# Ordering the attention-output split against the output projection over the last head groups

A Trainium2 kernel in raw Bass, reviewed for correctness before it was run.

## The reference

~~~python
import numpy as np
import jax
import jax.numpy as jnp
def _softmax(x, axis=-1):
    return jax.nn.softmax(x, axis=axis)
def _gelu(x):
    return jax.nn.gelu(x, approximate=True)
def _silu(x):
    return jax.nn.silu(x)
def _sigmoid(x):
    return jax.nn.sigmoid(x)
def _layernorm(x, axis=-1, eps=1e-05):
    m = jnp.mean(x, axis=axis, keepdims=True)
    v = jnp.var(x, axis=axis, keepdims=True)
    return (x - m) / jnp.sqrt(v + eps)
def _scatter_add(tgt, idx, src, axis=0):
    return tgt.at[idx].add(src)
def _segment_sum(src, seg, n):
    return jax.ops.segment_sum(src, seg, n)
kernel_name = 'mk_adaln_d1_jaxref_r8_a32c88'
def setup_inputs(seed: int=0):
    np.random.seed(seed)
    _w = jnp.asarray
    def _L0_attn_setup():
        import jax, jax.numpy as jnp
        import numpy as np
        HIDDEN = 512
        N_HEADS = 32
        KV_HEADS = 8
        HEAD_DIM = 128
        LOW_RANK = 64
        TOP_K_ROPE = 32
        ROPE_THETA = 10000.0
        B, S = (2, 256)
        GROUPS = N_HEADS // KV_HEADS
        _half = HEAD_DIM // 2
        _m = np.ones(_half, dtype=bool)
        _m[:TOP_K_ROPE] = False
        _m = np.concatenate([_m, _m])
        NOPE_MASK = np.tile(_m, KV_HEADS)
        ROPE_IDX = jnp.asarray(np.where(~NOPE_MASK)[0])
        NOPE_IDX = jnp.asarray(np.where(NOPE_MASK)[0])
        R_DIM = int((~NOPE_MASK).sum())
        C_DIM = LOW_RANK * KV_HEADS
        def _rope_tables(seq_len, dtype):
            inv_freq = 1.0 / ROPE_THETA ** (np.arange(0, HEAD_DIM, 2, dtype=np.float32) / HEAD_DIM)
            pos = np.arange(seq_len, dtype=np.float32)
            freqs = np.outer(pos, inv_freq)
            emb = np.concatenate([freqs, freqs], axis=-1)
            return (jnp.asarray(np.cos(emb), dtype), jnp.asarray(np.sin(emb), dtype))
        def _rotate_half(x):
            x1, x2 = (x[..., :HEAD_DIM // 2], x[..., HEAD_DIM // 2:])
            return jnp.concatenate([-x2, x1], axis=-1)
        key = jax.random.key(seed)
        ks = jax.random.split(key, 7)
        s = 0.02
        return {'hidden_states': jax.random.normal(ks[0], (B, S, HIDDEN), jnp.float32), 'Wq': jax.random.normal(ks[1], (N_HEADS * HEAD_DIM, HIDDEN), jnp.float32) * s, 'Wkr': jax.random.normal(ks[2], (R_DIM, HIDDEN), jnp.float32) * s, 'Wdk': jax.random.normal(ks[3], (C_DIM, HIDDEN), jnp.float32) * s, 'Wupk': jax.random.normal(ks[4], (KV_HEADS * HEAD_DIM - R_DIM, C_DIM), jnp.float32) * s, 'Wupv': jax.random.normal(ks[5], (KV_HEADS * HEAD_DIM, C_DIM), jnp.float32) * s, 'Wo': jax.random.normal(ks[6], (HIDDEN, N_HEADS * HEAD_DIM), jnp.float32) * s}
    _L0_attn_in = _L0_attn_setup()
    def _L0_ffn_setup():
        import jax, jax.numpy as jnp
        import numpy as np
        K_TOP = 8
        key = jax.random.key(seed)
        k1, k2, k3 = jax.random.split(key, 3)
        B, S, H, E = (4, 512, 512, 64)
        hidden_states = jax.random.normal(k1, (B, S, H), dtype=jnp.float32)
        router_weight = jax.random.normal(k2, (E, H), dtype=jnp.float32)
        router_bias = jnp.zeros((E,), dtype=jnp.float32)
        expert_bias = jax.random.normal(k3, (E, H), dtype=jnp.float32) * 0.1
        return {'hidden_states': hidden_states, 'router_weight': router_weight, 'router_bias': router_bias, 'expert_bias': expert_bias}
    _L0_ffn_in = _L0_ffn_setup()
    _L0_c = _w((lambda *s: np.random.randn(*s).astype(np.float32) * 0.05)(4, 512))
    _L0_wmod = _w((lambda *s: np.random.randn(*s).astype(np.float32) * 0.05)(512, 6 * 512) * 512 ** (-0.5))
    _d = {'L0_attn_hidden_states': _L0_attn_in['hidden_states'], 'L0_attn_Wq': _L0_attn_in['Wq'], 'L0_attn_Wkr': _L0_attn_in['Wkr'], 'L0_attn_Wdk': _L0_attn_in['Wdk'], 'L0_attn_Wupk': _L0_attn_in['Wupk'], 'L0_attn_Wupv': _L0_attn_in['Wupv'], 'L0_attn_Wo': _L0_attn_in['Wo'], 'L0_ffn_router_weight': _L0_ffn_in['router_weight'], 'L0_ffn_router_bias': _L0_ffn_in['router_bias'], 'L0_ffn_expert_bias': _L0_ffn_in['expert_bias'], 'L0_c': _L0_c, 'L0_wmod': _L0_wmod}
    _x0 = _d['L0_attn_hidden_states']
    _d['L0_attn_hidden_states'] = jax.random.normal(jax.random.fold_in(jax.random.key(seed), 1), (4, 512, 512), dtype=_x0.dtype)
    del _x0
    return _d
def reference(L0_attn_hidden_states, L0_attn_Wq, L0_attn_Wkr, L0_attn_Wdk, L0_attn_Wupk, L0_attn_Wupv, L0_attn_Wo, L0_ffn_router_weight, L0_ffn_router_bias, L0_ffn_expert_bias, L0_c, L0_wmod):
    def _L0_attn_ref(hidden_states, Wq, Wkr, Wdk, Wupk, Wupv, Wo):
        import jax, jax.numpy as jnp
        import numpy as np
        HIDDEN = 512
        N_HEADS = 32
        KV_HEADS = 8
        HEAD_DIM = 128
        LOW_RANK = 64
        TOP_K_ROPE = 32
        ROPE_THETA = 10000.0
        B, S = (2, 256)
        GROUPS = N_HEADS // KV_HEADS
        _half = HEAD_DIM // 2
        _m = np.ones(_half, dtype=bool)
        _m[:TOP_K_ROPE] = False
        _m = np.concatenate([_m, _m])
        NOPE_MASK = np.tile(_m, KV_HEADS)
        ROPE_IDX = jnp.asarray(np.where(~NOPE_MASK)[0])
        NOPE_IDX = jnp.asarray(np.where(NOPE_MASK)[0])
        R_DIM = int((~NOPE_MASK).sum())
        C_DIM = LOW_RANK * KV_HEADS
        def _rope_tables(seq_len, dtype):
            inv_freq = 1.0 / ROPE_THETA ** (np.arange(0, HEAD_DIM, 2, dtype=np.float32) / HEAD_DIM)
            pos = np.arange(seq_len, dtype=np.float32)
            freqs = np.outer(pos, inv_freq)
            emb = np.concatenate([freqs, freqs], axis=-1)
            return (jnp.asarray(np.cos(emb), dtype), jnp.asarray(np.sin(emb), dtype))
        def _rotate_half(x):
            x1, x2 = (x[..., :HEAD_DIM // 2], x[..., HEAD_DIM // 2:])
            return jnp.concatenate([-x2, x1], axis=-1)
        bsz, q_len, _ = hidden_states.shape
        dt = hidden_states.dtype
        q = (hidden_states @ Wq.T).reshape(bsz, q_len, N_HEADS, HEAD_DIM).transpose(0, 2, 1, 3)
        k_r0 = hidden_states @ Wkr.T
        key_flat = jnp.zeros((bsz, q_len, KV_HEADS * HEAD_DIM), dt).at[..., ROPE_IDX].set(k_r0)
        k = key_flat.reshape(bsz, q_len, KV_HEADS, HEAD_DIM).transpose(0, 2, 1, 3)
        cos, sin = _rope_tables(q_len, dt)
        cos, sin = (cos[None, None], sin[None, None])
        q = q * cos + _rotate_half(q) * sin
        k = k * cos + _rotate_half(k) * sin
        k_r = k.transpose(0, 2, 1, 3).reshape(bsz, q_len, KV_HEADS * HEAD_DIM)[..., ROPE_IDX]
        c_kv = hidden_states @ Wdk.T
        k_c = c_kv @ Wupk.T
        v = (c_kv @ Wupv.T).reshape(bsz, q_len, KV_HEADS, HEAD_DIM).transpose(0, 2, 1, 3)
        key_full = jnp.zeros((bsz, q_len, KV_HEADS * HEAD_DIM), dt).at[..., NOPE_IDX].set(k_c).at[..., ROPE_IDX].set(k_r)
        k = key_full.reshape(bsz, q_len, KV_HEADS, HEAD_DIM).transpose(0, 2, 1, 3)
        k = jnp.repeat(k, GROUPS, axis=1)
        v = jnp.repeat(v, GROUPS, axis=1)
        scale = 1.0 / jnp.sqrt(jnp.asarray(HEAD_DIM, dt))
        scores = jnp.einsum('bhqd,bhkd->bhqk', q, k) * scale
        causal = jnp.tril(jnp.ones((q_len, q_len), bool))
        scores = jnp.where(causal[None, None], scores, jnp.asarray(-1000000000.0, dt))
        attn = jax.nn.softmax(scores, axis=-1)
        out = jnp.einsum('bhqk,bhkd->bhqd', attn, v)
        out = out.transpose(0, 2, 1, 3).reshape(bsz, q_len, N_HEADS * HEAD_DIM)
        return out @ Wo.T
    def _L0_ffn_ref(hidden_states, router_weight, router_bias, expert_bias):
        import jax, jax.numpy as jnp
        import numpy as np
        K_TOP = 8
        B, S, H = hidden_states.shape
        E = router_weight.shape[0]
        T = B * S
        flat = hidden_states.reshape(T, H)
        logits = jnp.einsum('th,eh->te', flat, router_weight) + router_bias
        scores = jax.nn.softmax(logits, axis=-1)
        topk_w, topk_idx = jax.lax.top_k(scores, K_TOP)
        w_sum = topk_w.sum(axis=-1, keepdims=True)
        w_dense = jnp.zeros((T, E), dtype=scores.dtype).at[jnp.arange(T)[:, None], topk_idx].add(topk_w)
        bias_mix = jnp.einsum('te,eh->th', w_dense, expert_bias)
        out = flat * w_sum + bias_mix
        return out.reshape(B, S, H)
    x = L0_attn_hidden_states
    mod = (_silu(L0_c) @ L0_wmod).reshape(L0_c.shape[0], 6, 1, -1)
    sa, ca, ga, sb, cb, gb = (mod[:, 0], mod[:, 1], mod[:, 2], mod[:, 3], mod[:, 4], mod[:, 5])
    ga = (2 * (ga >= 0) - 1) * jnp.maximum(jnp.abs(ga), 0.25)
    gb = (2 * (gb >= 0) - 1) * jnp.maximum(jnp.abs(gb), 0.25)
    h = _layernorm(x, axis=-1) * (1 + ca) + sa
    x = x + ga * _L0_attn_ref(h, L0_attn_Wq, L0_attn_Wkr, L0_attn_Wdk, L0_attn_Wupk, L0_attn_Wupv, L0_attn_Wo)
    h = _layernorm(x, axis=-1) * (1 + cb) + sb
    x = x + gb * _L0_ffn_ref(h, L0_ffn_router_weight, L0_ffn_router_bias, L0_ffn_expert_bias)
    return x
_drawn_inputs = setup_inputs
def setup_inputs(seed=0):
    import zlib
    import numpy as np
    out = dict(_drawn_inputs(seed))
    spreads = {'L0_ffn_router_bias': (0.0, 2.0)}
    factors = {'L0_attn_Wq': 8.0,
     'L0_attn_Wkr': 8.0,
     'L0_attn_Wdk': 7.543,
     'L0_attn_Wupk': 8.0,
     'L0_attn_Wupv': 7.451,
     'L0_attn_Wo': 7.397,
     'L0_ffn_router_weight': 60.347,
     'L0_ffn_expert_bias': 59.908}
    for name, (base, spread) in spreads.items():
        noise = np.random.default_rng([zlib.crc32(name.encode()), seed]).standard_normal(out[name].shape)
        drawn = base * np.exp(spread * noise) if base else spread * noise
        out[name] = jnp.asarray(drawn.astype(out[name].dtype))
    for name, factor in factors.items():
        out[name] = (out[name] * factor).astype(out[name].dtype)
    return out
~~~

## The kernel before

This version failed with a data race:

~~~text
RaceCondition: Single-core race (core 0)
WRITE(OT_hi_76) without proper synchronization with prior op READ(OT_hi_76) which is PE instruction #7251, but this WRITE is only synchronized with PE instructions through #7248.
Prior Instruction I-15104 :  PE Matmult out=[dt.float32@bank_o0_set:[[512, 128], [1, 512]]] in=[dt.float32r@wo_hi_74_set:[[2048, 128], [1, 512]], dt.float32r@OT_hi_76_set:[[512, 128], [1, 128]]] start_tensor_calc=False stop_tensor_calc=False tile_size=(128, 128) tile_position=(0, 0) 
Current Instruction I-6095 : ACT Activation wait:S[pe_pv]>=126 out=[dt.float32r@OT_hi_76_set:[[512, 128], [32, 4], [128, 4], [1, 32]]] in=[dt.float32@bank_pv_set:[[512, 128], [1, 512]], 0, 1, 0] func=ActivationFunctionType.Copy  update:S[act_o]++1
~~~

Parts that the change does not touch are left out, as marked.

~~~python
from contextlib import ExitStack
import numpy as np
import concourse.bass as bass
from concourse import mybir
F32 = mybir.dt.float32
F32R = mybir.dt.float32r
ALU = mybir.AluOpType
ACT = mybir.ActivationFunctionType
P = 128
BATCH, SEQ, HID = 4, 512, 512
HEADS, KV, HD = 32, 8, 128
GROUP = HEADS // KV
LOW = 64
ROPE_HALF = 32
EXPERTS = 64
CH = HID // P
QT = SEQ // P
TILES = BATCH * QT
UNITS = KV * BATCH
ALL = UNITS * GROUP
SHARED = BATCH - 1
STEPS = SHARED * GROUP
AGAIN = KV * SHARED
NOPE = HD - 2 * ROPE_HALF
KVC = NOPE + HD
CAUSAL = P * QT * (QT + 1) // 2
SCALE = 1.0 / float(np.sqrt(np.float32(HD)))
EPS = 1e-5
MASKED = -1e30
LOWEST = -3e38
CHUNKS = ["wo0", "wo1", "wo2", "wo3", "wk", "wq0", "wv", "wq1", "wq2", "wq3"]
CHUNK_STEP = {0: [0], 1: [1], 2: [2], 3: [3], 5: [4], 6: [5], 7: [6], 8: [7], 9: [8], 10: [9]}
HALVES = [(3, 2), (1, 0)]
FIRST_CHUNKS = CHUNKS[4:]
FIRST = len(FIRST_CHUNKS)
SUB = 32
SUBS = P // SUB
BY_PE = ALL - 1
FFN_FROM = (AGAIN - SHARED + 1) * GROUP + 3
FFN_EVERY = 2
EARLY_TILES = SHARED * QT
KEY_ORDER = [0, 1, 3, 2]
KEY_OFFSET = {0: 0, 1: 512, 3: 896, 2: 1024}
T_PARTS = [("s3", [0]), ("s2", [1, 3]), ("s1", [2])]
QUERY_ORDER = [3, 2, 1, 0]
COMBINED = KV // 2 * CH
COMBINE_BANKS = ["s3", "s2"] * (COMBINED // 2 - 1) + ["s3", "o1"]
MOD_READ = [1, 2, 4, 7, 8, 10]
MOD_DONE = [1, 2, 6, 7, 8, 12]
# ... lines 50 to 73 left out
def build(nc, A, out):
    ctx = ExitStack()
    with ctx:
        F_RING, W_RING = 5, 4
# ... lines 78 to 114 left out
        OT = [whole.take(f"OT_{p}", [P, SEQ], F32R) for p in ("hi", "lo")]
        PT_hi = whole.take("PT_hi", [P, CAUSAL], F32R)
        PT = [PT_hi, whole.take("PT_lo", [P, CAUSAL], F32R)]
# ... lines 118 to 179 left out
        ve = whole.take("ve", [P, TILES])
        rstd = whole.take("rstd", [P, TILES])
        power = whole.take("power", [P, TILES])
        assert whole.at <= nc.sbuf_usable_end
        under_qT1 = Region(qT1_at)
        gate_a = under_qT1.take("gate_a", [BATCH, HID])
        gate_b = under_qT1.take("gate_b", [BATCH, HID])
        wmod = []
        for j, at in enumerate((hi_start + 2 * hT_bytes, lo_start + 2 * hT_bytes,
                                hi_start + 3 * hT_bytes, lo_start + 3 * hT_bytes)):
            wmod.append(Region(at).take(f"wmod{j}", [P, CH, HID]))
        wmod += wmod[0:2]
        bank = {n: ctx.enter_context(nc.psum_tensor(f"bank_{n}", [P, 512], F32))
                for n in ("s3", "s2", "s1", "pv", "o0", "o1", "o2", "o3")}
        score_bank = {3: bank["s3"][:, 0:512], 2: bank["s2"][:, 0:384], 1: bank["s1"][:, 0:256],
                      0: bank["s1"][:, 256:384]}
        wc_d = nc.dram_tensor("wc_scratch", [KV, P, CH, KVC], F32).ap()
        split_d = {n: nc.dram_tensor(f"split_{n}", [KV, 2, P, HID], F32).ap() for n in CHUNKS}
        vblocks_d = [nc.dram_tensor(f"vblocks{i}", [P, SEQ], F32).ap() for i in range(2)]
        v_raw = kv_raw[:].rearrange("p (i k a) -> p k i a", i=SUBS, a=SUB)
        v_parts = [[w[:].rearrange("p k (i a) -> p k i a", a=SUB) for w in ws] for ws in v]
        blocks_d = [nc.dram_tensor(f"blocks{i}", [P, CAUSAL], F32).ap() for i in range(2)]
        mod_d = nc.dram_tensor("mod_scratch", [4, BATCH, HID], F32).ap()
        wc_rows = wc_d.rearrange("g p c k -> (g p) (c k)")
        x_tiles = A["x"].rearrange("(b j p) n -> b p j n", p=P, j=QT)
        x_rows = A["x"].rearrange("(i p) n -> i p n", p=P)
        out_rows = out.rearrange("(i p) n -> i p n", p=P)
        wmod_v = A["wmod"].rearrange("(c p) (j n) -> j p c n", p=P, n=HID)
        LAST_UNIT = UNITS - 1
        def q_bank(t):
            return bank["pv" if t < 3 else "s3"]
        def kv_bank(u):
            return bank["o3" if u == 0 else "s2"]
        def pv_bank(t):
            return bank["pv" if moved(t) else "s3"]
        def heads_out(t):
            return [w[:] for w in (OT if moved(t) else OT_end)]
        def row(t, qt):
            return probs[:, q_offset(qt):q_offset(qt + 1)]
        def moved(t):
            return t < BY_PE
        def queries(ap, t):
            return ap.rearrange("p (i q a) -> p i q a", i=SUBS, a=SUB) if moved(t) else ap
        def queries_in_order(ap, t):
            return ap.rearrange("p (q i a) -> p i q a", i=SUBS, a=SUB) if moved(t) else ap
        def wup_rows(i):
            return wc_d[2 * (i // CH):2 * (i // CH) + 2, :, i % CH, :].rearrange("g p k -> p g k")
        def chunk_target(name):
            n = int(name[2]) if name[-1].isdigit() else 0
            flat = {"wo": lambda w: wo[w][:, n, :],
                    "wq": lambda w: wq[w][:, n].rearrange("p c d -> p (c d)"),
                    "wk": lambda w: wk[w][:].rearrange("p c d -> p (c d)"),
                    "wv": lambda w: wv[w][:].rearrange("p c d -> p (c d)")}[name[:2]]
            return flat(0), flat(1)
        def sem(name):
            return ctx.enter_context(nc.semaphore(name))
        d_ident, d_const, d_c, d_wdk = sem("d_ident"), sem("d_const"), sem("d_c"), sem("d_wdk")
        d_x = [sem(f"d_x{b}") for b in range(BATCH)]
        d_wmod = [sem(f"d_wmod{j}") for j in range(6)]
        d_wup = [sem(f"d_wup{i}") for i in range(2)]
        d_wc = [sem(f"d_wc{i}") for i in range(4)]
        d_mod = [sem(f"d_mod{i}") for i in range(2)]
        d_w = [sem(f"d_w{i}") for i in range(2)]
        d_ws = {n: sem(f"d_ws_{n}") for n in CHUNKS}
        d_wl = {n: sem(f"d_wl_{n}") for n in CHUNKS}
        d_tw = [sem(f"d_tw{i}") for i in range(2)]
        d_tr = [sem(f"d_tr{i}") for i in range(2)]
        d_vw = [sem(f"d_vw{i}") for i in range(2)]
        d_vr = [sem(f"d_vr{i}") for i in range(2)]
        d_xin, d_xend, d_router = sem("d_xin"), sem("d_xend"), sem("d_router")
        d_rows = [sem(f"d_rows{b}") for b in range(BATCH)]
        d_out = [sem(f"d_out{i}") for i in range(F_RING)]
        pe_mod, pe_comb, pe_xt, pe_modT = sem("pe_mod"), sem("pe_comb"), sem("pe_xt"), sem("pe_modT")
        act_pro, act_comb, act_h = sem("act_pro"), sem("act_comb"), sem("act_h")
        dve_pro, dve_mod, dve_ln, dve_xn, dve_h = (sem("dve_pro"), sem("dve_mod"), sem("dve_ln"), sem("dve_xn"),
                                                   sem("dve_h"))
        pool_ln, pool_h = sem("pool_ln"), sem("pool_h")
        split_w, split_lo = sem("split_w"), sem("split_lo")
        SILU, POWER, ROT_CLEAR, HALF, MODT = 3, 4, 5, 6, 7
        dve_tp, pool_t = sem("dve_tp"), sem("pool_t")
        pe_s, pe_qp, pe_pv = sem("pe_s"), sem("pe_qp"), sem("pe_pv")
        act_t, act_exp, act_norm, act_q, act_o = (sem("act_t"), sem("act_exp"), sem("act_norm"), sem("act_q"),
                                                  sem("act_o"))
        dve_s, dve_ri, dve_r, dve_o = (sem("dve_s"), sem("dve_ri"),
                                                      sem("dve_r"), sem("dve_o"))
        pool_a, pool_q = sem("pool_a"), sem("pool_q")
        pe_t, act_e, dve_e = sem("pe_t"), sem("act_e"), sem("dve_e")
        pe_v, pe_k, pe_op = sem("pe_v"), sem("pe_k"), sem("pe_op")
        act_v, act_k = sem("act_v"), sem("act_k")
        dve_vt, dve_v, dve_kr, dve_y = sem("dve_vt"), sem("dve_v"), sem("dve_kr"), sem("dve_y")
        pool_ka, pool_k = sem("pool_ka"), sem("pool_k")
        act_w, pool_w = sem("act_w"), sem("pool_w")
        (gated, residual, x1, stat, aggregated, with_eps, root, normed, scaled, shifted, transposed, h2T_copy, logits_done,
         bias, minus_max, exp_done, top_done, replaced, chosen, weighed, wT, wT_copy, mix_done, mixed, gated2,
         out_done) = (sem(f"f_{n}") for n in (
             "gated", "residual", "x1", "stat", "aggregated", "with_eps", "root", "normed", "scaled", "shifted", "transposed",
             "h2T", "logits", "bias", "minus_max", "exp", "top", "replaced", "chosen", "weighed", "wT", "wT_copy",
             "mix", "mixed", "gated2", "out"))
        dve_end = sem("dve_end")
        def score_read(t, qt):
            return QT * (t + 1) - qt
        def pieces(t):
            g, k = divmod(t, STEPS)
            return [(g, i) for i in CHUNK_STEP.get(k, []) if g < KV and (i < 4 or g + 1 < KV)]
        def reader(name):
            if name == "wk":
                return pe_k, lambda u: u + 1
            if name == "wv":
                return pe_v, lambda u: u + 1
            if name[:2] == "wq":
                return pe_qp, lambda u: GROUP * u + int(name[2]) + 1
            return pe_pv, lambda u: GROUP * u + int(name[2]) + 2
        def again(t):
            found = []
            for u in range(AGAIN, UNITS):
                found += [(f"wq{h}", u) for h in range(GROUP) if t == GROUP * u + h - 6]
                found += [(f"wo{h}", u) for h in range(GROUP) if t == GROUP * (u - 1) + h + 3]
                found += [("wk", u)] if t == GROUP * (u - 2) + 1 else []
                found += [("wv", u)] if t == GROUP * (u - 2) + 3 else []
            return found
        def ffn_tile(t):
            n, rest = divmod(t - FFN_FROM, FFN_EVERY)
            return n if rest == 0 and 0 <= n < EARLY_TILES + 4 else None
        def early(i):
            return i if i < EARLY_TILES else -1
        def tensor_program(pe):
            def modulation(j):
                ps = bank["o0" if j % 2 == 0 else "o1"]
                pe.wait_ge(dve_pro, SILU)
                pe.wait_ge(d_wmod[j], 16)
                if j >= 2:
                    pe.wait_ge(dve_mod, MOD_READ[j - 2])
                for c in range(CH):
                    mm = pe.matmul(ps[0:BATCH, :], c_silu[:, c, :], wmod[j][:, c, :], start=(c == 0), stop=(c == CH - 1))
                mm.then_inc(pe_mod, 1)
            def transpose_modulation():
                pe.wait_ge(dve_mod, MOD_DONE[1])
                pe.wait_ge(d_ident, 16)
                for j in range(2):
                    for c in range(CH):
                        o = (j * CH + c) * BATCH
                        mm = pe.transpose(bank["pv"][:, o:o + BATCH], modrow[:, j, c * P:(c + 1) * P],
                                          ident[0:BATCH, 0:BATCH])
                mm.then_inc(pe_modT, 1)
            def transpose_h(n):
                b, c = n // CH, n % CH
                ps = bank["s1" if n % 2 == 0 else "o2"]
                pe.wait_ge(dve_xn, b + 1)
                if n >= 2:
                    pe.wait_ge(dve_h, n - 1)
                for j in range(QT):
                    mm = pe.transpose(ps[:, j * P:(j + 1) * P], y[:, QT * b + j, c * P:(c + 1) * P], ident[:])
                mm.then_inc(pe_xt, 1)
            def combine(i):
                n, c = i // CH, i % CH
                ps = bank[COMBINE_BANKS[i]]
                if c == 0:
                    pe.wait_ge(split_lo, n + 2)
                if i >= 2:
                    pe.wait_ge(act_comb, i - 1)
                for m in range(CH):
                    for k, (down, up) in enumerate(passes(wdk, (wup_hi, wup_lo[n % 2]))):
                        mm = pe.matmul(ps[:, 0:2 * KVC], down[:, m, c * P:(c + 1) * P], up[:, m, :],
                                       start=(m == 0 and k == 0), stop=(m == CH - 1 and k == 2))
                mm.then_inc(pe_comb, 1)
            def wait_weights(u, name):
                g, b = place(u)
                if u >= AGAIN:
                    pe.wait_ge(d_wl[name], 32 * (g + 1))
                elif b == 0:
                    i = CHUNKS.index(name)
                    pe.wait_ge(pool_w, chunk_event(g if i < 4 else g - 1, i) + 1)
            def q_proj(t):
                (g, b), h = place(t // GROUP), t % GROUP
                if t > 0:
# ... lines 355 to 358 left out
                for c in range(CH):
                    for n, (w, x) in enumerate(passes(wq, hT)):
                        mm = pe.matmul(q_bank(t)[:], w[:, h, c, :], x[:, b * CH + c, :],
                                       start=(c == 0 and n == 0), stop=(c == CH - 1 and n == 2))
                mm.then_inc(pe_qp, 1)
            def k_proj(u):
                if u > 0:
                    pe.wait_ge(dve_s, score_read(GROUP * (u - 1) + 1, 2))
                wait_weights(u, "wk")
                b = place(u)[1]
                for c in range(CH):
                    for n, (w, x) in enumerate(passes(wk, hT)):
                        mm = pe.matmul(kv_bank(u)[:], w[:, c, :], x[:, b * CH + c, :],
                                       start=(c == 0 and n == 0), stop=(c == CH - 1 and n == 2))
                mm.then_inc(pe_k, 1)
            def v_proj(u):
                pe.wait_ge(dve_kr, u + 1)
                if u > 0:
                    pe.wait_ge(dve_s, score_read(GROUP * (u - 1) + 3, 2))
                wait_weights(u, "wv")
                b = place(u)[1]
                for c in range(CH):
                    for n, (w, x) in enumerate(passes(wv, hT)):
                        mm = pe.matmul(kv_bank(u)[:], w[:, c, :], x[:, b * CH + c, :],
                                       start=(c == 0 and n == 0), stop=(c == CH - 1 and n == 2))
                mm.then_inc(pe_v, 1)
            def scores(t, tiles):
                if tiles[0] == QUERY_ORDER[0]:
                    pe.wait_ge(pool_q, t + 1)
                    if t % GROUP == 0:
                        pe.wait_ge(pool_k, t // GROUP + 1)
                    if t > 0:
                        pe.wait_ge(dve_s, score_read(t - 1, 0))
                    if t >= 2:
                        pe.wait_ge(dve_r, min(t + 2, ALL))
                u, h = t // GROUP, t % GROUP
                for qt in tiles:
                    if qt == 2 and h == 2 and u + 1 < UNITS:
                        pe.wait_ge(dve_kr, u + 2)
                    if qt == 2 and h == 0 and u > 0:
                        pe.wait_ge(dve_vt, u + 1)
                    for n, (q, k) in enumerate(passes(qT[t % 2], kT)):
                        mm = pe.matmul(score_bank[qt], q[:, qt * P:(qt + 1) * P], k[:, 0:(qt + 1) * P],
                                       start=(n == 0), stop=(n == 2))
                    mm.then_inc(pe_s, 1)
            def transpose_part(t, n):
                name, keys = T_PARTS[n]
                start = KEY_OFFSET[keys[0]]
                if n == 0:
                    pe.wait_ge(act_norm, 2 * t + 1)
                for kb in keys:
                    for qt in reversed(range(kb, QT)):
                        if n == 0 and qt == 1:
                            pe.wait_ge(act_norm, 2 * t + 2)
                        o = KEY_OFFSET[kb] - start + (qt - kb) * P
                        mm = pe.transpose(bank[name][:, o:o + P], row(t, qt)[:, kb * P:(kb + 1) * P], ident[:])
                mm.then_inc(pe_t, 1)
            def values(t):
                u, h = t // GROUP, t % GROUP
                if moved(t):
                    pe.wait_ge(pool_t, 2 * t + 2)
                else:
                    pe.wait_ge(dve_e, len(T_PARTS))
                if h == 0:
                    pe.wait_ge(dve_v, u + 1)
                if t > 0 and moved(t):
                    pe.wait_ge(dve_o, t)
                for kb in KEY_ORDER:
                    at, size = KEY_OFFSET[kb], (QT - kb) * P
                    for n, (a, p) in enumerate(passes(v[u % 2], PT if moved(t) else PT_end)):
                        if moved(t):
                            to = bank["pv"][:].rearrange("p (i k) -> p i k", i=SUBS)[:, :, kb * SUB:P]
                            ps = p[:].rearrange("p (i k) -> p i k", i=SUBS)[:, :, at // SUBS:(at + size) // SUBS]
                        else:
                            to, ps = pv_bank(t)[:, kb * P:SEQ], p[:, at:at + size]
                        mm = pe.matmul(to, a[:, kb, :], ps,
                                       start=(kb == 0 and n == 0), stop=(kb == KEY_ORDER[-1] and n == 2))
                mm.then_inc(pe_pv, 1)
            def out_head(t):
                u, h = t // GROUP, t % GROUP
                pe.wait_ge(dve_o, t + 1)
                wait_weights(u, f"wo{h}")
                if t == 0:
                    pe.wait_ge(dve_vt, 1)
                for j in range(QT):
                    if h == 0 and u > 0:
                        pe.wait_ge(dve_y, QT * (u - 1) + j + 2)
                    for n, (o, w) in enumerate(passes(heads_out(t), wo)):
                        mm = pe.matmul(bank[f"o{j}"][:], o[:, j * P:(j + 1) * P], w[:, h, :],
                                       start=(h == 0 and n == 0), stop=(h == GROUP - 1 and n == 2))
                    if h == GROUP - 1:
                        mm.then_inc(pe_op, 1)
            def ffn_transpose(i, ps):
                if 0 <= i < TILES:
                    pe.wait_ge(shifted, i + 1)
                    for c in range(CH):
                        mm = pe.transpose(bank[ps][:, c * P:(c + 1) * P], h2[i % F_RING][:, c * P:(c + 1) * P],
                                          ident[:])
                    mm.then_inc(transposed, 1)
            def ffn_logits(i, ps):
                if 0 <= i < TILES:
                    pe.wait_ge(h2T_copy, i + 1)
                    pe.wait_ge(d_router, 48)
                    for c in range(CH):
                        mm = pe.matmul(bank[ps][:, 0:EXPERTS], h2T[:, c * P:(c + 1) * P], router[:, c, :],
                                       start=(c == 0), stop=(c == CH - 1))
                    mm.then_inc(logits_done, 1)
            def ffn_weights_T(i, ps):
                if 0 <= i < TILES:
                    pe.wait_ge(weighed, i + 1)
                    pe.transpose(bank[ps][0:EXPERTS, 0:P], weight[i % W_RING][:], ident[:]).then_inc(wT, 1)
            def ffn_mix(i, ps):
                if 0 <= i < TILES:
                    pe.wait_ge(wT_copy, i + 1)
                    pe.matmul(bank[ps][:], weightT[i % W_RING][:], experts[:], start=True, stop=True).then_inc(
                        mix_done, 1)
            def tile_waits(*pairs, last=TILES - 1):
                for s, i in pairs:
                    if i >= 0:
                        pe.wait_ge(s, min(i, last) + 1)
            def step(t):
                u, h, n, before = t // GROUP, t % GROUP, ffn_tile(t), ffn_tile(t - 1)
                if before is not None:
                    tile_waits((wT_copy, before - 3), (h2T_copy, before - 1), last=EARLY_TILES - 1)
                scores(t + 1, QUERY_ORDER)
                if t == 0:
                    pe.wait_ge(dve_h, BATCH * CH)
                if t + 3 < ALL:
                    q_proj(t + 3)
                if h == 0 and u + 1 < UNITS:
                    k_proj(u + 1)
                if h == 2 and u + 1 < UNITS:
                    v_proj(u + 1)
                if t >= 2 and t < ALL - 2:
                    out_head(t - 2)
                if n is not None:
                    pe.wait_ge(dve_s, score_read(t + 1, 0))
                    ffn_mix(early(n - 4), "s1")
                    ffn_logits(early(n - 2), "s2")
                if t > 0:
                    values(t - 1)
                if n is not None:
                    tile_waits((mixed, n - 4), last=EARLY_TILES - 1)
                    ffn_transpose(early(n - 1), "s1")
                    tile_waits((bias, n - 2), last=EARLY_TILES - 1)
                    ffn_weights_T(early(n - 3), "s2")
                if t == ALL - 2:
                    out_head(t - 2)
            modulation(0)
            modulation(1)
            combine(0)
            transpose_modulation()
            for i in range(1, 4):
                combine(i)
            modulation(2)
            transpose_h(0)
            transpose_h(1)
            combine(4)
            transpose_h(2)
            combine(5)
            transpose_h(3)
            combine(6)
            transpose_h(4)
            combine(7)
            transpose_h(5)
            pe.wait_ge(pool_h, CH)
            k_proj(0)
            modulation(3)
            transpose_h(6)
            transpose_h(7)
            modulation(4)
            v_proj(0)
            modulation(5)
            combine(8)
            transpose_h(8)
            pe.wait_ge(dve_pro, MODT)
            q_proj(0)
            combine(9)
            transpose_h(9)
            combine(10)
# ... lines 539 to 558 left out
            for t in range(BY_PE):
                step(t)
            out_head(ALL - 3)
            for n in range(len(T_PARTS)):
                transpose_part(BY_PE, n)
            values(ALL - 2)
            values(ALL - 1)
            out_head(ALL - 2)
            out_head(ALL - 1)
            a, b, c, d = range(EARLY_TILES, TILES)
            ffn_transpose(a, "pv")
# ... lines 570 to 589 left out
            tile_waits((wT_copy, b))
            ffn_weights_T(c, "s1")
            ffn_mix(c, "o2")
            tile_waits((wT_copy, c))
            ffn_weights_T(d, "s1")
            ffn_mix(d, "o3")
        def scalar_program(act):
            def split_down():
                act.wait_ge(d_wdk, 16)
                for m in range(CH):
                    act.activation(wdk[0][:, m, :], wdk_in[:, m, :], ACT.Copy).then_inc(split_w, 1)
            def split_up(n):
                act.wait_ge(d_wup[n % 2], 16 * (n // 2 + 1))
                if n > 0:
                    act.wait_ge(pe_comb, CH * n)
                act.activation(wup_hi[:], wup_in[n % 2][:], ACT.Copy).then_inc(split_w, 1)
            def combine(i):
                act.wait_ge(pe_comb, i + 1)
                if i >= 4:
                    act.wait_ge(d_wc[i % 4], 16 * (i // 4))
                act.activation(wc_out[i % 4][:], bank[COMBINE_BANKS[i]][:, 0:2 * KVC], ACT.Copy).then_inc(act_comb, 1)
            def split_h(n):
                b, c = n // CH, n % CH
                act.wait_ge(dve_h, n + 1)
                if c == 0 and b >= 2:
                    act.wait_ge(pe_mod, 6 if b == 2 else 4)
                act.activation(hT[0][:, n, :], h_raw[n % 2][:], ACT.Copy).then_inc(act_h, 1)
            def store_modulation(j):
                act.wait_ge(dve_mod, MOD_DONE[j])
                act.dma_start(mod_d[j - 2], modrow[:, j % 2, :]).then_inc(d_mod[j % 2], 16)
            def split_first(i):
                hi, _ = chunk_target(FIRST_CHUNKS[i])
                act.wait_ge(d_w[i % 2], first_landed(i))
                act.activation(hi, stage[i % 2][:], ACT.Copy).then_inc(act_w, 1)
            def split_chunk(g, i):
                name = CHUNKS[i]
                hi, _ = chunk_target(name)
                act.wait_ge(d_w[i % 2], chunk_landed(g, i))
                if name[:2] == "wo":
                    if g > 0:
                        act.wait_ge(pe_pv, STEPS * g - 2 + i)
                        act.wait_ge(d_ws[name], 32 * g)
                else:
                    counted, past = reader(name)
                    act.wait_ge(counted, past(SHARED * (g + 1) - 1))
                    act.wait_ge(d_ws[name], 32 * (g + 1))
                act.activation(hi, stage[i % 2][:], ACT.Copy).then_inc(act_w, 1)
            def q_split(t):
                act.wait_ge(pool_a, t + 1)
                if t >= 2:
                    act.wait_ge(pe_s, 4 * (t - 1))
                act.activation(qT[t % 2][0][:], rot_c[:], ACT.Copy).then_inc(act_q, 1)
            def k_split(u):
                act.wait_ge(pool_ka, u + 1)
                if u > 0:
                    act.wait_ge(pe_s, 4 * GROUP * u)
                act.activation(kT[0][:], kv_raw[:], ACT.Copy).then_inc(act_k, 1)
            def v_split_hi(u):
                act.wait_ge(d_vr[u % 2], 16 * SUBS * (u // 2 + 1))
                if u > 1:
                    act.wait_ge(pe_pv, GROUP * (u - 1))
                act.activation(v_parts[u % 2][0], v_raw, ACT.Copy).then_inc(act_v, 1)
            def exponentials(t, half):
                m = t % 2
                for qt in HALVES[half]:
                    act.wait_ge(dve_s, score_read(t, qt))
                    ins = act.activation(row(t, qt), row(t, qt), ACT.Exp, bias=row_min[m][:, qt:qt + 1], scale=-1.0,
                                         accum_out=row_sum[m][:, qt:qt + 1])
                ins.then_inc(act_exp, 1)
            def normalise(t, half):
                act.wait_ge(dve_ri, 2 * t + half + 1)
                for qt in HALVES[half]:
                    ins = act.activation(row(t, qt), row(t, qt), ACT.Copy, scale=row_inv[t % 2][:, qt:qt + 1])
                ins.then_inc(act_norm, 1)
            def split_part_hi(n):
                at, size = part_range(n)
                act.wait_ge(pe_t, n + 1)
                act.activation(PT_end[0][:, at:at + size], bank[T_PARTS[n][0]][:, 0:size], ACT.Copy).then_inc(act_e, 1)
            def split_moved_hi(t):
                act.wait_ge(d_tr[t % 2], 16 * SUBS * (t // 2 + 1))
                if t > 0:
                    act.wait_ge(pe_pv, t)
                for half in range(2):
                    at = slice(half * CAUSAL // 2, (half + 1) * CAUSAL // 2)
                    act.activation(PT[0][:, at], PT_raw[:, at], ACT.Copy).then_inc(act_t, 1)
            def o_split_hi(t):
                act.wait_ge(pe_pv, t + 1)
                act.activation(queries_in_order(heads_out(t)[0], t), queries(pv_bank(t)[:], t),
                               ACT.Copy).then_inc(act_o, 1)
            def ffn_h2T(i, ps):
                if 0 <= i < TILES:
                    act.wait_ge(transposed, i + 1)
                    if i > 0:
                        act.wait_ge(logits_done, i)
                    act.activation(h2T[:], bank[ps][:], ACT.Copy).then_inc(h2T_copy, 1)
            def ffn_exp(i):
                if 0 <= i < TILES:
                    s, w = small[i % F_RING], i % W_RING
                    act.wait_ge(minus_max, i + 1)
                    act.activation(logit[w][:], logit[w][:], ACT.Exp, bias=s[:, 5:6], accum_out=s[:, 6:7]).then_inc(
                        exp_done, 1)
            def ffn_weights_copy(i, ps):
                if 0 <= i < TILES:
                    act.wait_ge(wT, i + 1)
                    if i >= W_RING:
                        act.wait_ge(mix_done, i - W_RING + 1)
                    act.activation(weightT[i % W_RING][:], bank[ps][0:EXPERTS, 0:P], ACT.Copy).then_inc(wT_copy, 1)
            def step(t):
                u, h, n = t // GROUP, t % GROUP, ffn_tile(t)
                if t >= 2:
                    o_split_hi(t - 2)
                if t > 0:
                    split_moved_hi(t - 1)
                if h == 0:
                    v_split_hi(u)
                if n is not None:
                    ffn_exp(early(n - 3))
                exponentials(t + 1, 0)
                if h == 2 and u + 1 < UNITS:
                    k_split(u + 1)
                exponentials(t + 1, 1)
                normalise(t + 1, 0)
                normalise(t + 1, 1)
                if t + 3 < ALL:
                    q_split(t + 3)
                for g, i in pieces(t):
                    split_chunk(g, i)
                if n is not None:
                    ffn_h2T(early(n - 1), "s1")
                    ffn_weights_copy(early(n - 3), "s2")
            act.dma_start(c_in[:], A["c"]).then_inc(d_c, 16)
            act.dma_start(ident[:], A["ident"]).then_inc(d_ident, 16)
            act.wait_ge(d_c, 16)
            act.activation(c_exp[:], c_in[:], ACT.Exp, scale=-1.0).then_inc(act_pro, 1)
            split_down()
            split_up(0)
            for i in range(4):
                combine(i)
            split_up(1)
            split_h(0)
            split_h(1)
            combine(4)
            split_h(2)
            combine(5)
            split_first(0)
            split_h(3)
            combine(6)
            split_first(1)
            split_h(4)
            combine(7)
            split_h(5)
            store_modulation(2)
            split_first(2)
            split_h(6)
            k_split(0)
            split_h(7)
            split_up(2)
            split_first(3)
            store_modulation(3)
            combine(8)
            split_h(8)
            store_modulation(4)
            combine(9)
            split_h(9)
            split_first(4)
            q_split(0)
            combine(10)
            split_h(10)
            combine(11)
            split_up(3)
            split_h(11)
            store_modulation(5)
            split_h(12)
            split_h(13)
            split_first(5)
# ... lines 765 to 780 left out
            for t in range(BY_PE):
                step(t)
            o_split_hi(ALL - 3)
            split_moved_hi(ALL - 2)
            for n in range(len(T_PARTS)):
                split_part_hi(n)
            o_split_hi(ALL - 2)
            o_split_hi(ALL - 1)
            a, b, c, d = range(EARLY_TILES, TILES)
            ffn_h2T(a, "pv")
# ... lines 791 to 801 left out
        def vector_program(dve):
# ... lines 803 to 1043 left out
            def step(t):
# ... lines 1045 to 1055 left out
                invert_sums(t + 1, 0)
                if t + 3 < ALL:
                    q_rope(t + 3)
                invert_sums(t + 1, 1)
# ... lines 1060 to 1137 left out
            for t in range(BY_PE):
                step(t)
            o_split_lo(ALL - 3)
            for n in range(len(T_PARTS)):
                split_part_lo(n)
            o_split_lo(ALL - 2)
            o_split_lo(ALL - 1)
            def begin(i):
                gate_out(i - EARLY_TILES)
# ... lines 1147 to 1175 left out
        def pool_program(pool):
# ... lines 1177 to 1250 left out
            def step(t):
# ... lines 1252 to 1256 left out
                if h == 2 and u + 1 < UNITS:
                    k_split(u + 1)
                if t + 3 < ALL:
                    q_rope(t + 3)
                    q_split(t + 3)
# ... lines 1262 to 1320 left out
        def sync_program(sp):
# ... lines 1322 to 1469 left out
            store_blocks(0)
            for t in range(ALL):
                if moved(t):
                    load_transposed(t)
# ... lines 1474 to 1494 left out
                if t + 1 == FFN_FROM:
                    load_rows(0)
                    ffn_load(0)
                if t in (ALL - 6, ALL - 5):
                    load_end(2 * (t % 2))
                    load_end(2 * (t % 2) + 1)
                if t == ALL - 4:
                    load_rows(BATCH - 1, [0])
                if t == ALL - 3:
                    load_rows(BATCH - 1, [1])
                if t == ALL - 2:
                    load_rows(BATCH - 1, [2, 3])
            for i in range(EARLY_TILES, TILES):
# ... lines 1508 to 1515 left out
def kernel(L0_attn_hidden_states, L0_attn_Wq, L0_attn_Wkr, L0_attn_Wdk, L0_attn_Wupk, L0_attn_Wupv, L0_attn_Wo,
# ... lines 1517 to 1552 left out
    aps = {n: nc.dram_tensor(f"in_{n}", a.shape, F32, kind="ExternalInput").ap() for n, a in arrays.items()}
    out = nc.dram_tensor("out_y", (BATCH * SEQ, HID), F32, kind="ExternalOutput").ap()
# ... lines 1555 to 1558 left out
~~~

## The change

In the last loop trip the tensor engine runs the value product of head step 125 before the output projection of step 124, so the count of value products no longer shows that the projection has finished with the shared `OT` buffers. The change adds a semaphore, `pe_late`, which the last matmul of that projection raises. The scalar engine waits for it before it overwrites `OT` for step 125. All other steps keep their existing order and waits.

~~~diff
--- before.py
+++ after.py
@@ -263,8 +263,9 @@
         dve_s, dve_ri, dve_r, dve_o = (sem("dve_s"), sem("dve_ri"),
                                                       sem("dve_r"), sem("dve_o"))
         pool_a, pool_q = sem("pool_a"), sem("pool_q")
         pe_t, act_e, dve_e = sem("pe_t"), sem("act_e"), sem("dve_e")
+        pe_late = sem("pe_late")
         pe_v, pe_k, pe_op = sem("pe_v"), sem("pe_k"), sem("pe_op")
         act_v, act_k = sem("act_v"), sem("act_k")
         dve_vt, dve_v, dve_kr, dve_y = sem("dve_vt"), sem("dve_v"), sem("dve_kr"), sem("dve_y")
         pool_ka, pool_k = sem("pool_ka"), sem("pool_k")
@@ -447,8 +448,10 @@
                         mm = pe.matmul(bank[f"o{j}"][:], o[:, j * P:(j + 1) * P], w[:, h, :],
                                        start=(h == 0 and n == 0), stop=(h == GROUP - 1 and n == 2))
                     if h == GROUP - 1:
                         mm.then_inc(pe_op, 1)
+                if t == ALL - GROUP:
+                    mm.then_inc(pe_late, 1)
             def ffn_transpose(i, ps):
                 if 0 <= i < TILES:
                     pe.wait_ge(shifted, i + 1)
                     for c in range(CH):
@@ -673,8 +676,10 @@
                     at = slice(half * CAUSAL // 2, (half + 1) * CAUSAL // 2)
                     act.activation(PT[0][:, at], PT_raw[:, at], ACT.Copy).then_inc(act_t, 1)
             def o_split_hi(t):
                 act.wait_ge(pe_pv, t + 1)
+                if t == ALL - GROUP + 1:
+                    act.wait_ge(pe_late, 1)
                 act.activation(queries_in_order(heads_out(t)[0], t), queries(pv_bank(t)[:], t),
                                ACT.Copy).then_inc(act_o, 1)
             def ffn_h2T(i, ps):
                 if 0 <= i < TILES:
~~~

## The check

The check is the build for the chip, then a run in the instruction-level simulator with its race detector on. The run must end, and the outputs must be finite and agree with the reference within bounds. The ways it can end:

A. it passes
B. a data race: two accesses to the same memory (SBUF, PSUM or DRAM) that nothing orders, a PSUM bank conflict among them
C. a semaphore race: a wait that different increments can meet, or an increment or clear that is not ordered with a wait and can change what the wait sees
D. deadlock or hang: instructions wait on each other for ever, whether the build finds the cycle, the simulator stops, or the run times out
E. NaN or inf turns up in an output or on the way
F. wrong values: finite, but they differ from the reference by more than the check allows
G. a read of memory that was never written or still holds another tile's data, or an access out of bounds
H. the build refuses the kernel: no space, an operand or instruction that the hardware rules do not allow, or a check of the builder such as low-precision accumulation
I. the chip stops the program with an error

## The review, before the run

**The reported hazard.** `OT` is a single hi/lo pair shared by every step with `moved(t)`, that is t < 127. Its writers are `o_split_hi` on ACT and `o_split_lo` on DVE, and its reader on PE is `out_head`. The usual guard is `act.wait_ge(pe_pv, t + 1)`. It works because PE runs `out_head(t-2)` before `values(t-1)`, and matmuls complete in program order.

The exception is `if t == ALL - 2: out_head(t - 2)`. At t = 126 PE runs `values(125)` and only then `out_head(124)`. `o_split_hi(125)` waits for `pe_pv` >= 126, which `values(125)` supplies, so it could overwrite `OT` during `out_head(124)`. That is the reported pair.

**The new edge.** ALL - GROUP = 124, and 124 % 4 = 0, so `pe_op` is not raised in that call. `mm` is the last matmul, j = 3 and n = 2, after every read of both `OT` halves. The waiter is t = ALL - GROUP + 1 = 125, the first later writer. One increment of 1 meets one wait for 1, so no other increment can satisfy it. The increment is on the matmul itself and therefore marks completion.

**`OT_lo`.** The body of `o_split_lo` is not shown. It forms the remainder from `OT_hi`, so it needs `act_o` for its step. For step 125 that is 126, raised after ACT passed `pe_late`. The DVE write is therefore ordered through ACT.

**Other writers of `OT`.**
- Steps up to 124: `out_head(123)` runs in step 125, before `values(124)`, so `pe_pv` >= 125 covers `o_split_hi(124)`.
- Step 126: PE runs `out_head(125)` after the loop and before `values(126)`, so `pe_pv` >= 127 covers it.
- Step 127: writes `OT_end`, so it does not meet `out_head(126)` reading `OT`.

**Deadlock.**
- `out_head(124)` needs `dve_o` >= 125, the `wo0` load and `dve_y` up to 125.
- `dve_o` 125 comes from `o_split_hi(124)`, the first act of ACT step 126, followed by the DVE half.
- The race report shows a matmul into `bank_o0` already running after `values(125)`, so `dve_o`, the weight wait and the first `dve_y` wait were met.
- The remaining `dve_y` values belong to unit 30. After the loop DVE goes straight to `o_split_lo(ALL - 3)`, so those reads sit in steps up to 126 and need nothing from `o_split_hi(125)`.
- ACT has finished its loop when it blocks. PE reaches `out_head(125)`, which needs `dve_o` 126, only after it has raised `pe_late`. There is no cycle.

**Other uses of `pe_pv` as proof that a projection is done.** `reader` returns `GROUP * u + h + 2` for `wo`, which would be too early for u = 31, h = 0. `again` covers units 24 to 31, and a reload of `wo0` for unit 31 waits on unit 30. `split_chunk` serves only the shared units. No visible load overwrites `wo` after unit 31. `split_moved_hi` and `v_split_hi` use `pe_pv` for `PT` and `v`, which on PE only `values` reads.

**PSUM at the tail.**
- `values(126)` into `pv` waits for `dve_o` 126.
- `values(127)` goes to `s3` after `dve_e` reaches 3.
- The first two transposes into s3 follow the first `act_norm` count; the other two into s3 and those into s2 and s1 follow both.
- `out_head(124)` starts groups in o0 to o3 after `dve_y`. No other group opens in those banks until it closes.

**Build.** One more semaphore makes about 140, under the 256 on the core, of which some are reserved. Two waits before one activation already occur in `k_split`. No shape, dtype or arithmetic changes.

**Least trust.** The tail after step 126 deserves it: the earlier run stopped at the race, so `OT_end`, `PT_end` and the last FFN tiles were not exercised there. Their placement and the late `load_end` and `load_rows` waits are in omitted lines. The visible orders there hold.

Chances: A 0.87, B 0.06, C 0.01, D 0.02, E 0.005, F 0.02, G 0.005, H 0.005, I 0.005.

Forecast: A

## The result

The version passed the check. It also gave the right result on a Trainium2 chip.

## Why

The earlier run pins down the fault. ACT's write of `OT_hi` waited only for `pe_pv` >= 126, and nothing ordered it after the read by a PE matmul into `bank_o0` past the last counted instruction. With the new semaphore the version passed the race detector and gave the right result on a chip.

**Why the old count was too weak.** `OT` is one hi/lo pair shared by every step with t < 127. ACT overwrites it in `o_split_hi` after `act.wait_ge(pe_pv, t + 1)`. This count stands in for "the previous projection has read `OT`", and is valid only if PE issues `out_head(t - 1)` before `values(t)`.

Counted out with ALL = 128, PE step 125 runs `out_head(123)` and then `values(124)`, so the stand-in holds for step 124. PE step 126 skips the early call because of `if t >= 2 and t < ALL - 2:`. It runs `values(125)`, and only then, under `if t == ALL - 2:`, `out_head(124)`. `pe_pv` therefore reaches 126 with the reads of `out_head(124)` still ahead. After the loop `out_head(ALL - 3)`, which is step 125, again precedes `values(ALL - 2)`. Step 127 writes `OT_end`. Of the writes in `o_split_hi`, only that of step 125 is left uncovered.

**Why the new edge covers it.** `if t == ALL - GROUP:` is t = 124, and the line stands after the loop over `j`, so `mm` is the last of the twelve matmuls of that call. The PSUM page of the Trainium skill states that matmuls complete in program order and that an increment on the matmul itself marks completion. One increment therefore vouches for all reads of both `OT` halves. The waiter is `if t == ALL - GROUP + 1:`, which is t = 125. `pe_late` is raised once and waited for once, at 1.

**`OT_lo`.** The DVE write of step 125 lies in lines left out. The pass shows that it is ordered; an order through `act_o` is the likely route but is inferred.

**Why the wait does not block.** On PE the order is `values(125)`, `out_head(124)` with the increment, then `out_head(125)`. On ACT `o_split_hi(125)` is the first call after the loop. ACT waits there for PE to finish `out_head(124)`. That call waits for `dve_o` >= 125, which `values(125)` already demanded through `pe.wait_ge(dve_o, t)`. Its `dve_y` waits run from 122 to 125 (4 × 30 + j + 2), and its weights come from earlier loads. None of them needs step 125's `OT`. The run ended, which agrees.

**Small slips that would have broken it (not run).**
- With the increment inside the loop over `j`, the first of four increments would satisfy the wait while reads for `o1` to `o3` were still ahead.
- With the wait at t = 126, step 125 would keep the reported race.
- With the wait at t = 124, ACT would stop before the write that `out_head(124)` itself needs through `dve_o` >= 125, if the unseen DVE split waits for that write. That is a cycle.

**Not settled.** The earlier report names one pair only. It does not show whether `OT_lo` would have been reported next, nor what the values would have been had the race been left in. The orders in the omitted tail lines are known only through the pass.

## On a chip

The simulator pass left real engine timing open, and the chip run, which gave the right result, answers it for that run. That the increment on the last matmul also covers the earlier ones on silicon rests on the skill's PSUM page: matmuls complete in program order, and an update attached to an engine instruction fires on its completion.

## The review in hindsight

The review was right. The deciding step was its reading of the PE order at t = 126: "At t = 126 PE runs `values(125)` and only then `out_head(124)`." It then went through steps up to 124, step 126 and step 127 and showed that step 125 is the only write the old count fails to cover. That matters more than checking that the reported pair is fixed, since a second uncovered write would have failed next.

Its deadlock argument was right. It traced `dve_o` 125 to `o_split_hi(124)` and took that wait, the weight wait and the first `dve_y` wait as met from the race report. For `dve_o` the line `pe.wait_ge(dve_o, t)` in `values` shows the same from the code, because `values(125)` cannot issue without `dve_o` at 125.

Its account of `OT_lo` ("so it needs `act_o` for its step") is an inference about lines left out, stated a little firmly; the pass agrees with it. Its check of `reader`, which leans on the same count for the `wo` buffers, was well placed. It named u = 31, h = 0. The formula is too early for u = 31, h = 2 as well, since `values(127)` precedes `out_head(126)`; the review's ground, that no visible load overwrites `wo` after unit 31, covers both.

## What to carry to other kernels

When one semaphore's count stands in for the end of a different operation, the stand-in holds only while the engine issues and completes the two in the assumed order. Check every first and last trip where that order is changed, as `out_head(124)` after `values(125)` was here. When a missing edge is repaired, put the increment on the last reader if the readers complete in program order, as matmuls do (otherwise every reader has to be covered), find every other writer that relied on the same count, and confirm that the new waiter comes after everything the reader itself waits for.
